# A change to a kernel

A Trainium2 kernel in raw Bass. Each change is traced through the code before it is run; then its result is given, and at the end why.

## The inputs

From the reference program:

~~~python
kernel_name = 'mk_flamingo_gated_d4_seqx_r4_6bbbd5'
~~~

The reference program's inputs, by name, type and shape:

~~~text
x: float32 [8, 256, 256]
ctx_1024: float32 [8, 77, 256]
mask_BxSxS2_bf1: bool [8, 256, 77]
g_xattn: float32 [4]
g_ffn: float32 [4]
L0_xattn_Wq: float32 [256, 256]
L0_xattn_bq: float32 [256]
L0_xattn_Wk: float32 [256, 256]
L0_xattn_bk: float32 [256]
L0_xattn_Wv: float32 [256, 256]
L0_xattn_bv: float32 [256]
L0_xattn_Wo: float32 [256, 256]
L0_xattn_bo: float32 [256]
L0_ffn_router_w: float32 [256, 8]
L0_ffn_router_b: float32 [8]
L0_ffn_sw1: float32 [256, 512]
L0_ffn_sb1: float32 [512]
L0_ffn_sw2: float32 [512, 256]
L0_ffn_sb2: float32 [256]
L0_ffn_rw1: float32 [8, 256, 512]
L0_ffn_rb1: float32 [8, 512]
L0_ffn_rw2: float32 [8, 512, 256]
L0_ffn_rb2: float32 [8, 256]
L1_xattn_Wq: float32 [256, 1024]
L1_xattn_Wkv: float32 [256, 2048]
L1_xattn_Wo: float32 [1024, 256]
L1_xattn_null_kv: float32 [2, 64]
L1_xattn_q_scale: float32 [64]
L1_xattn_k_scale: float32 [64]
L1_xattn_ln_in_g: float32 [256]
L1_xattn_ln_in_b: float32 [256]
L1_xattn_ln_ctx_g: float32 [256]
L1_xattn_ln_ctx_b: float32 [256]
L1_xattn_ln_out_g: float32 [256]
L1_xattn_ln_out_b: float32 [256]
L1_ffn_Wr: float32 [256, 8]
L1_ffn_br: float32 [8]
L1_ffn_W1: float32 [8, 256, 1024]
L1_ffn_b1: float32 [8, 1024]
L1_ffn_W2: float32 [8, 1024, 256]
L1_ffn_b2: float32 [8, 256]
L2_xattn_Wq: float32 [256, 1024]
L2_xattn_bq: float32 [1024]
L2_xattn_Wk: float32 [256, 1024]
L2_xattn_bk: float32 [1024]
L2_xattn_Wv: float32 [256, 1024]
L2_xattn_bv: float32 [1024]
L2_xattn_Wo: float32 [1024, 256]
L2_xattn_bo: float32 [256]
L2_ffn_gate_W: float32 [8, 256]
L2_ffn_gate_b: float32 [8]
L2_ffn_wi_W: float32 [1024, 256]
L2_ffn_wi_b: float32 [1024]
L2_ffn_wo_W: float32 [256, 1024]
L2_ffn_wo_b: float32 [256]
L2_ffn_lora_A: float32 [8, 4, 256]
L2_ffn_lora_B: float32 [8, 1024, 4]
L3_xattn_Wq: float32 [256, 256]
L3_xattn_bq: float32 [256]
L3_xattn_Wk: float32 [256, 256]
L3_xattn_bk: float32 [256]
L3_xattn_Wv: float32 [256, 256]
L3_xattn_bv: float32 [256]
L3_xattn_Wo: float32 [256, 256]
L3_xattn_bo: float32 [256]
L3_ffn_gate_w: float32 [8, 256]
L3_ffn_gate_bias: float32 [8]
L3_ffn_w1: float32 [8, 256, 256]
L3_ffn_w3: float32 [8, 256, 256]
L3_ffn_w2: float32 [8, 256, 256]
L3_ffn_sw1: float32 [512, 256]
L3_ffn_sw3: float32 [512, 256]
L3_ffn_sw2: float32 [256, 512]
~~~

## The kernel

This version passes the check below. Parts that the changes do not touch are left out, as marked.

~~~python
from contextlib import ExitStack
import concourse.bass as bass
import numpy as np
from concourse import mybir
F32 = mybir.dt.float32
# ... lines 6 to 11 stand in the diff
P = 128
NBATCH = 8
SEQ = 256
D = 256
DC = D // P
TOKENS = NBATCH * SEQ
TILES = TOKENS // P
TPB = SEQ // P
CTX = 77
# ... lines 21 to 28 left out
BLOCK = 256
BLOCKS = (2 * TOKENS + 8 * (BLOCK - 1)) // BLOCK
MARKS = 2 * BLOCKS + 1
# ... lines 32 to 47 left out
class Tally:
# ... lines 49 to 55 left out
    def value(self):
        return self.i * self.per + (self.base + self.k)
class Step:
# ... lines 59 to 62 left out
    def did(self, ins):
        self.t.add(ins)
    def then(self, ins):
        self.t.add(ins)
        self.engine.wait_ge(self.t.sem, self.t.value())
# ... lines 68 to 71 left out
def build(nc, dram, out, stages):
    with ExitStack() as whole:
# ... lines 74 to 81 left out
        def resident(name, shape, dt=F32):
            return whole.enter_context(nc.sbuf_tensor(name, shape, dt))
        psum = whole.enter_context(nc.psum_tensor("psum", [P, 8, BANK], F32))
        x = resident("residual", [P, TILES, D])
        ident = resident("identity", [P, P])
        half = resident("half", [P, TILES])
        zero = resident("zero", [P, 1])
        half32 = resident("half32", [P, TPB * HEADS])
        ctxT = resident("ctx_features", [P, DC, NBATCH * CTX])
        g_all = resident("g_all", [P, 8])
        tg = resident("tg", [P, 8])
        rank = resident("ranks", [P, TILES, 8])
        stats = resident("stats", [P, TILES, 6])
        mv = resident("mv", [P, TILES, 2])
        var = resident("var", [P, TILES])
# ... lines 97 to 103 stand in the diff
        homes.update(rows_room(nc, stages))
# ... lines 105 to 111 stand in the diff
            env["slots"] = nc.dram_tensor("slots", (2 * TOKENS + BLOCKS * BLOCK, D), F32, kind="Internal").ap()
        env["context_ready"] = False
        env["out"] = out
# ... lines 115 to 117 left out
        for (_, a), (_, f), following in zip(attentions, expert_layers, [n for kind, n in attentions[1:]] + [None]):
            with ExitStack() as pair:
                front = front_part(env, pair, f)
                with ExitStack() as scope:
                    attention_layer(env, scope, a, front)
                clear_semaphores()
                with ExitStack() as scope:
                    ffn_layer(env, scope, f, following, front)
# ... lines 126 to 136 left out
def shared_room(nc, stages):
    homes = {}
    for kind, n in stages:
# ... lines 140 to 149 left out
        elif cfg.get("routed"):
            hc = UNIT // P // (2 if cfg["act"] == "silu" else 1)
            takes = [[(f"{k}{q}", [P, hc, BLOCK], F32R) for k in ("hidden_h", "hidden_l") for q in range(2)]
                     + [(f"block_rows{q}", [P, BLOCK // P, D], F32) for q in range(2)]
# ... lines 154 to 160 stand in the diff
                     + [("w2h0", [P, UNIT // P, D], F32R)]]
        for rows in takes:
            with ExitStack() as room:
                for k, shape, dt in rows:
                    homes[name, k] = room.enter_context(nc.sbuf_tensor(f"{name}_{k}_home", shape, dt))
    return homes
def rows_room(nc, stages):
    homes = {}
    for kind, n in stages:
        cfg = (ATTN if kind == "a" else FFN)[n]
        with ExitStack() as room:
            homes[cfg["name"], "xT"] = room.enter_context(nc.sbuf_tensor(f"{cfg['name']}_xT_home", [P, DC, TOKENS], F32))
    return homes
# ... lines 174 to 179 left out
def rows_part(env, n, sb, xn, depth, bank, stated):
# ... lines 181 to 184 left out
    xT = env["homes"][name, "xT"]
    banks, places = depth
    sems = {k: env["sem"](f"{name}r_{k}") for k in (
        "loaded", "chain", "var_done", "rooted", "rstd_done", "once", "stats2", "x_normed", "x_turned", "x_out")}
# ... lines 189 to 195 left out
    def variance(dve, k, tiles):
        step = Step(dve, sems["chain"], base=k)
# ... lines 198 to 209 left out
    def invert(dve, k):
        dve.wait_ge(sems["rooted"], k + 1)
        nc.vector.reciprocal(rstd[:], rstd[:]).then_inc(sems["rstd_done"], 1)
    def normalise(dve, k, b):
# ... lines 214 to 216 left out
        for tile in range(b * TPB, (b + 1) * TPB):
            last = nc.vector.tensor_scalar(xn(tile), x[:, tile, :], mv[:, tile, 0:1], rstd[:, tile:tile + 1],
                                           ALU.subtract, ALU.mult)
# ... lines 220 to 278 left out
def context_part(env, n, sb, work, weights_loaded, rows):
    cfg = ATTN[n]
    nc, dram, psum, ident = env["nc"], env["dram"], env["psum"], env["ident"]
    name, hd, keys = cfg["name"], cfg["hd"], cfg["keys"]
    inner = HEADS * hd
    NC = inner // P
    keysT, values = (env["homes"][name, k] for k in ("keysT", "values"))
    own, rope = cfg["l2norm"], cfg["rope"]
    HALF = NBATCH // 2 * CTX
# ... lines 288 to 292 left out
    if own:
# ... lines 294 to 307 left out
        source = ctxnT
    else:
# ... lines 310 to 312 left out
        source = env["ctxT"]
# ... lines 314 to 327 left out
    sems = {k: env["sem"](f"{name}c_{k}") for k in (
        "early_in", "loaded", "null_in", "weights_in", "late_in", "chain", "cleared", "k_ready", "k_out", "v_ready", "v_out",
        "shaped", "bias_scaled", "cstats", "cvar_done", "crstd_done", "ctxn_done", "ctx_turned", "ctx_out", "squares",
        "squared", "rooted", "inverted", "k_normed", "kn_turned", "kn_out")}
# ... lines 332 to 579 left out
    def key_scales(dve):
        step = Step(dve, sems["chain"])
# ... lines 582 to 587 left out
    def narrow_keys(dve):
        step = Step(dve, sems["chain"])
# ... lines 590 to 592 left out
        wide = [P, NC * NBATCH, CTX]
# ... lines 594 to 602 left out
    def own_squares(dve, combine_to, combine_end):
        step = Step(dve, sems["chain"])
# ... lines 605 to 610 left out
        for b in range(NBATCH):
            dve.wait_ge(sems["rooted"], b + 1)
            nc.vector.reciprocal(rn[b % 3][:], rn[b % 3][:]).then_inc(sems["inverted"], 1)
# ... lines 614 to 653 left out
def emit_statistics(nc, dve, source, into, stats_done, var_done, rows=P, tiles=TILES, ready=False):
    stats, mv, var = into["stats"], into["mv"], into["var"]
    if not ready:
        for t in range(tiles):
            last = nc.vector.bn_stats(stats[0:rows, t, :], source[0:rows, t, :])
# ... lines 659 to 661 left out
        last = nc.vector.bn_aggr(mv[0:rows, t, :], stats[0:rows, t, :])
# ... lines 663 to 665 left out
def front_part(env, pair, n):
# ... lines 667 to 673 left out
    gate = env["tg"][:, 4 + n:5 + n]
    def sb(nm, shape, dt=F32):
        return pair.enter_context(nc.sbuf_tensor(f"{name}_{nm}", shape, dt))
    wr, rb = sb("wr", [P, DC, NR]), sb("rb", [P, E])
    logits = sb("logits", [P, TILES, E])
    xT = env["homes"][name, "xT"]
    loads = [(wr[:, :, 0:E + LR], dram[f"{name}_wr"]), (rb[:], dram[f"{name}_rb"].partition_broadcast(P))]
    if LR:
# ... lines 682 to 687 stand in the diff
        f["xn_ring"] = sb("xn", [P, 2, TPB, D])
        f["low_rank"] = sb("low_rank", [P, TILES, NR - E])
        xn = lambda b: f["xn_ring"][:, b % 2]
        HC = UNIT // P
        with ExitStack() as room:
            for s in range(2):
                f[f"w1raw{s}"] = room.enter_context(nc.sbuf_tensor(f"{name}_w1raw{s}", [P, DC, UNIT], F32))
                f[f"w2raw{s}"] = room.enter_context(nc.sbuf_tensor(f"{name}_w2raw{s}", [P, HC, D], F32))
                loads += [(f[f"w1raw{s}"][:], dram[f"{name}_w1"][s]), (f[f"w2raw{s}"][:], dram[f"{name}_w2"][s])]
        with ExitStack() as room:
            f["hl"] = room.enter_context(nc.sbuf_tensor(f"{name}_hl", [P, 2, HC, CHUNK], F32R))
# ... lines 699 to 713 left out
    sems = {k: env["sem"](f"{name}f_{k}") for k in (
        "loaded", "stored", "chain", "var_done", "rstd_done", "normed", "row_gated", "row_added", "turned", "staged",
        "routed", "logits_out")}
    step = {}
# ... lines 718 to 730 left out
    def variance(dve, b):
        chain = step.setdefault("chain", Step(dve, sems["chain"]))
        for tile in range(b * TPB, (b + 1) * TPB):
            last = nc.vector.bn_stats(stats[:, tile, :], x[:, tile, :])
        chain.then(last)
        for tile in range(b * TPB, (b + 1) * TPB):
            last = nc.vector.bn_aggr(mv[:, tile, :], stats[:, tile, :])
        chain.then(last)
# ... lines 739 to 743 left out
    def normalise(dve, b):
# ... lines 745 to 747 left out
        for h in range(TPB):
            tile = b * TPB + h
            last = nc.vector.tensor_scalar(xn(b)[:, h, :], x[:, tile, :], mv[:, tile, 0:1], rstd[:, tile:tile + 1],
                                           ALU.subtract, ALU.mult)
        last.then_inc(sems["normed"], 1)
    def gate_row(pool):
        pool.wait_ge(sems["loaded"], 16 * len(loads))
        nc.gpsimd.tensor_tensor(row[:], row[:], gate.to_broadcast([P, D]), ALU.mult).then_inc(sems["row_gated"], 1)
    def add_row(pool, b):
# ... lines 757 to 759 left out
        nc.gpsimd.tensor_tensor(x[:, tiles(b), :], x[:, tiles(b), :], row[:].unsqueeze(1).to_broadcast([P, TPB, D]),
# ... lines 761 to 782 left out
    def logits_out(dve, b, bank):
# ... lines 784 to 789 left out
        else:
            last = nc.vector.tensor_tensor(logits[:, tiles(b), :], made[:, :, 0:E],
                                           rb[:].unsqueeze(1).to_broadcast([P, TPB, E]), ALU.add)
# ... lines 793 to 795 left out
    f.update(load=load, store=store, variance=variance, power=power, normalise=normalise, turn=turn,
             turned_out=turned_out, route=route, logits_out=logits_out, turned_left=sems["staged"],
             logits_left=sems["logits_out"], gate_row=gate_row if row is not None else None, add_row=add_row)
    return f
def ffn_layer(env, scope, n, following, front):
    cfg = FFN[n]
    nc = env["nc"]
    def sb(name, shape, dt=F32):
        return scope.enter_context(nc.sbuf_tensor(f"{cfg['name']}_{name}", shape, dt))
    routed = cfg.get("routed", False)
    t = dict(front=front, last=following is None)
# ... lines 807 to 813 stand in the diff
        t["xh"], t["xl"] = (env["homes"][cfg["name"], k] for k in ("xh", "xl"))
        t["u3"] = sb("u3", [96, TOKENS], F32R)
    t["work"] = {"ctxnT": sb("spare", [P, DC * NBATCH * CTX])} if following is not None and own_follows(n) else {}
    r_sync, r_vector = (find_rows if routed else choose_low_rank)(env, scope, n, t)
    e_sync, e_gpsimd, e_tensor, e_scalar, e_vector, credits = (routed_experts if routed else experts)(env, scope, n, t)
    tables = (lambda name, shape, dt=F32: sb(f"c_{name}", shape, dt)) if routed else carve(
        front["xn_ring"][:].rearrange("p r t d -> p (r t d)"))
    if following is not None:
        rows = rows_part(env, following, tables, *t["rows_places"](ATTN[following]), t["stated"])
# ... lines 823 to 861 left out
class Choice:
    def __init__(self, env, n, sb, sems, logits):
        nc, E = env["nc"], FFN[n]["experts"]
        self.nc, self.sems, self.logits, self.rank = nc, sems, logits, env["rank"]
        self.a, self.b, self.c, self.oh1, self.oh2 = (sb(nm, [P, TILES, E]) for nm in ("ra", "rexp", "rc", "oh1", "oh2"))
        self.m1, self.m2 = sb("m1", [P, TILES]), sb("m2", [P, TILES])
    def over(self, v):
        return v.unsqueeze(2).to_broadcast([P, TILES, 8])
    def shift(self, dve, step):
        nc = self.nc
        step.then(nc.vector.tensor_reduce(self.m1[:], self.logits[:], AX.X, ALU.max))
        nc.vector.tensor_tensor(self.a[:], self.logits[:], self.over(self.m1[:]), ALU.subtract).then_inc(
            self.sems["shifted"], 1)
    def exponentials(self, act):
        act.wait_ge(self.sems["shifted"], 1)
        self.nc.scalar.activation(self.b[:], self.a[:], ACT.Exp).then_inc(self.sems["exped"], 1)
    def softmax_rows(self, dve, step, dst):
        nc = self.nc
        self.shift(dve, step)
        dve.wait_ge(self.sems["exped"], 1)
        step.then(nc.vector.tensor_reduce(self.m2[:], self.b[:], AX.X, ALU.add))
        step.then(nc.vector.reciprocal(self.m2[:], self.m2[:]))
        step.then(nc.vector.tensor_tensor(dst[:], self.b[:], self.over(self.m2[:]), ALU.mult))
    def first_largest(self, step, dst, values):
        nc = self.nc
        step.then(nc.vector.tensor_reduce(self.m1[:], values[:], AX.X, ALU.max))
        step.then(nc.vector.tensor_tensor(dst[:], values[:], self.over(self.m1[:]), ALU.is_equal))
        step.then(nc.vector.tensor_tensor(dst[:], dst[:], self.rank[:], ALU.mult))
        step.then(nc.vector.tensor_reduce(self.m2[:], dst[:], AX.X, ALU.max))
        step.then(nc.vector.tensor_tensor(dst[:], dst[:], self.over(self.m2[:]), ALU.is_equal))
    def second_largest(self, step, values, spare):
        step.then(self.nc.vector.scalar_tensor_tensor(spare[:], self.oh1[:], -HUGE, values[:], ALU.mult, ALU.add))
        self.first_largest(step, self.oh2, spare)
# ... lines 895 to 908 stand in the diff
    m2 = choose.m2
    thresholds, up_to = sb("thresholds", [P, E, 8]), sb("up_to", [P, E, E])
    block_index = sb("block_index", [P, BLOCKS, E])
    totals, scan, behind = (sb(nm, [P, TILES, E]) for nm in ("totals", "scan", "behind"))
    spread8 = sb("spread8", [P, E, 8])
    used, ends, starts = (sb(nm, [P, E]) for nm in ("used", "ends", "starts"))
# ... lines 915 to 925 stand in the diff
        t["slot_of"], unfilled = sb("slot_of", [P, 2 * BLOCKS], I32), sb("unfilled", [P, 2 * BLOCKS])
    t.update({k: sems[k] for k in ("rows_done", "blocks_done", "table_done", "slots_done")}, exponentials=choose.exponentials)
    def sync(sp):
        for dst, src in consts:
            sp.dma_start(dst, src).then_inc(sems["consts"], 16)
    def choose_two(dve, step):
        if n in (0, 3):
            choose.softmax_rows(dve, step, c)
            values = c
            if n == 3:
                step.then(nc.vector.tensor_tensor(b[:], c[:], rb[:].unsqueeze(1).to_broadcast([P, TILES, E]), ALU.add))
                values = b
        else:
            values = logits
        choose.first_largest(step, oh1, values)
        choose.second_largest(step, values, a)
# ... lines 942 to 958 stand in the diff
        step.then(nc.vector.tensor_copy(totals[:].rearrange("p t e -> p (t e)"),
                                        psum[:, 6, TILES * E:2 * TILES * E]))
        have, other, d = totals, scan, 1
        while d < TILES:
            step.did(nc.vector.tensor_copy(other[:, 0:d, :], have[:, 0:d, :]))
# ... lines 964 to 966 left out
        dve.wait_ge(sems["consts"], 16 * len(consts))
        step.then(nc.vector.tensor_tensor(spread8[:], counts.rearrange("p o e -> p e o").to_broadcast([P, E, 8]),
                                          thresholds[:], ALU.is_gt))
        step.then(nc.vector.tensor_reduce(used[:], spread8[:], AX.X, ALU.add))
        step.then(nc.vector.tensor_tensor(spread8[:], used[:].unsqueeze(1).to_broadcast(wide), up_to[:], ALU.mult))
        step.then(nc.vector.tensor_reduce(ends[:], spread8[:], AX.X, ALU.add))
        step.did(nc.vector.tensor_tensor(starts[:], ends[:], used[:], ALU.subtract))
        step.then(nc.vector.tensor_tensor(other[:], have[:], totals[:], ALU.subtract))
        step.then(nc.vector.tensor_tensor(other[:], other[:], psum[:, 6, 0:TILES * E].rearrange(
            "p (t e) -> p t e", e=E), ALU.add))
        step.then(nc.vector.scalar_tensor_tensor(other[:], starts[:].unsqueeze(1).to_broadcast(pairs), float(BLOCK),
                                                 other[:], ALU.mult, ALU.add))
        first = totals
        step.then(nc.vector.tensor_tensor(first[:], oh1[:], oh2[:], ALU.subtract))
# ... lines 981 to 988 stand in the diff
        nc.vector.tensor_scalar(t["block_expert"][:], expert_f[:], float(E - 1), None, ALU.min).then_inc(
            sems["blocks_done"], 1)
# ... lines 991 to 1006 stand in the diff
            some = slice(q * 8, q * 8 + 8)
            nc.vector.tensor_tensor(same_row[:, some, :], low_row[:, some].unsqueeze(2).to_broadcast([P, 8, P]),
# ... lines 1009 to 1018 stand in the diff
        step.then(nc.vector.tensor_scalar(wrapped[:], source[:], float(TOKENS), -float(TOKENS), ALU.is_ge, ALU.mult))
        nc.vector.tensor_tensor(t["token_of"][:], source[:], wrapped[:], ALU.add).then_inc(sems["table_done"], 1)
        if direct:
            step.then(nc.vector.tensor_tensor(unfilled[:], unfilled[:], env["pads"][:], ALU.mult))
            nc.vector.tensor_tensor(t["slot_of"][:], source[:], unfilled[:], ALU.add).then_inc(sems["slots_done"], 1)
    def vector(dve):
        step = Step(dve, sems["chain"])
# ... lines 1026 to 1031 stand in the diff
        if own_follows(n):
            t["ahead"]["normalise_start"](dve)
        decode_rows(dve, step)
    def count_chosen(pe):
        pe.wait_ge(sems["chosen"], 1)
        choice = oh1[:].rearrange("p t e -> p (t e)")
        nc.tensor.matmul(psum[:, 6, 0:TILES * E], before[:], choice, start=True, stop=True)
        nc.tensor.matmul(psum[:, 6, TILES * E:2 * TILES * E], ones[:], choice, start=True,
# ... lines 1040 to 1049 stand in the diff
    return sync, vector
def choose_low_rank(env, scope, n, t):
    cfg = FFN[n]
    nc = env["nc"]
    name, E = cfg["name"], cfg["experts"]
    def sb(nm, shape, dt=F32):
        return scope.enter_context(nc.sbuf_tensor(f"{name}_{nm}_sb", shape, dt))
    sems = {k: env["sem"](f"{name}_{k}") for k in ("chain", "shifted", "exped", "masked")}
    choose = Choice(env, n, sb, sems, t["front"]["logits"])
    um = t["um"] = sb("um", [P, TILES, 96])
    t.update(exponentials=choose.exponentials, masked=sems["masked"])
    def sync(sp):
        pass
    def vector(dve):
        step = Step(dve, sems["chain"])
        choose.softmax_rows(dve, step, choose.c)
        choose.first_largest(step, choose.oh1, choose.c)
        with_r = [P, TILES, E, cfg["lora"]]
        LR = E * cfg["lora"]
        for q in range(3):
            third = lambda v: v[:, :, q * LR:(q + 1) * LR].rearrange("p t (e r) -> p t e r", r=cfg["lora"])
            last = nc.vector.tensor_tensor(third(um), third(t["front"]["low_rank"]),
                                           choose.oh1[:].unsqueeze(3).to_broadcast(with_r), ALU.mult)
        last.then_inc(sems["masked"], 1)
    return sync, vector
def experts(env, scope, n, t):
    cfg = FFN[n]
    nc, dram, psum, x, ident, front = env["nc"], env["dram"], env["psum"], env["x"], env["ident"], t["front"]
    name, U = cfg["name"], cfg["units"]
    HC = UNIT // P
    xT, xh, xl, u3 = front["xT"], t["xh"], t["xl"], t["u3"]
    gate = env["tg"][:, 4 + n:5 + n]
    def sb(nm, shape, dt=F32):
        return scope.enter_context(nc.sbuf_tensor(f"{name}_{nm}_sb", shape, dt))
    home = lambda k: env["homes"][name, k]
    w1raw, w2raw = ([front[f"{k}raw{u}"] for u in range(U)] for k in ("w1", "w2"))
# ... lines 1086 to 1089 left out
    hh, hl = sb("hh", [P, 2, HC, CHUNK], F32R), front["hl"]
# ... lines 1091 to 1094 left out
    sems = {k: env["sem"](f"{name}x_{k}") for k in (
        "bias_in", "lora_in", "x_high", "x_low", "w1_high", "w1_low", "w2_high", "w2_low", "lora_high", "lora_low",
        "u_turned", "u_high", "u_low", "hidden", "product", "activated", "lowered", "added", "stated")}
# ... lines 1098 to 1200 left out
    def vector(dve):
        def low(out, whole, part, sem):
            nc.vector.tensor_tensor(out, whole, part.bitcast(F32), ALU.subtract).then_inc(sems[sem], 1)
# ... lines 1204 to 1255 left out
    t.update(operands_left=operands_left, banks_left=banks_left, stated=stated, rows_places=rows_places,
             slots_left=lambda sp: None)
# ... lines 1258 to 1265 left out
def routed_experts(env, scope, n, t):
    cfg = FFN[n]
    nc, dram, psum, x, ident = env["nc"], env["dram"], env["psum"], env["x"], env["ident"]
# ... lines 1269 to 1281 left out
    gate, zero = env["tg"][:, 4 + n:5 + n], env["zero"][:]
    BT = BLOCK // P
    DEPTH = 4 // per_expert
    ROWS_IN = 16 * BT
    own, direct = own_follows(n), t["direct"]
# ... lines 1287 to 1289 left out
    def sb(nm, shape, dt=F32):
        return scope.enter_context(nc.sbuf_tensor(f"{name}_{nm}_sb", shape, dt))
# ... lines 1292 to 1314 left out
            return (lambda tile: t["xn_all"][:, tile, :]), (4, None), lambda b: psum[:, b % 4, :]
# ... lines 1316 to 1328 left out
    sems = {k: env["sem"](f"{name}x_{k}") for k in (
        ["stated", "output_stored", *(f"row_in{s}" for s in range(DEPTH)), "turned", "turned_out", "hidden_out", "multiplied", "result_out",
         "combined", "silu_out", "rows_in0", "hid_ready", "w1_high", "w1_low", "w2_high", "w2_low",
         "block_low", "rounded", "lowered", "rows_in1", "stored0", "stored1"]
        + [f"{kind}_in{k}" for k in range(DEPTH * per_expert) for kind in "wb"] + [f"gathered{k}" for k in range(RING)])}
# ... lines 1334 to 1375 left out
    def sync(sp):
# ... lines 1377 to 1380 left out
        def weights(b, s, freed):
            expert = sp.value_load(t["block_expert"][0:1, bass.ds(b, 1)], min_val=0, max_val=cfg["experts"] - 1)
            units = [expert * per_expert + u for u in range(per_expert)]
            for u, unit in enumerate(units):
# ... lines 1385 to 1388 left out
                if freed and direct and not silu and u == per_expert - 1:
# ... lines 1390 to 1392 left out
        def biases(what, s):
            expert, units = what
            if b2_row:
                sp.dma_start(b2_row[s][:], dram[f"{name}_b2"][bass.ds(expert, 1), :].to_broadcast([P, D])).then_inc(
# ... lines 1397 to 1406 left out
        def body(b, i, s, ahead):
            what = weights(b + DEPTH, s, True) if ahead >= DEPTH else None
            if not direct:
# ... lines 1410 to 1415 left out
        if direct:
            for s in range(2):
                sp.wait_ge(sems[f"stored{s}"], 16 * BT * len(range(s, BLOCKS, 2)))
# ... lines 1419 to 1425 left out
    def slots_left(sp):
        for j in range(RING if direct else 2 * NBATCH, 2 * NBATCH):
# ... lines 1428 to 1430 left out
    def store_output(sp):
        for b in range(NBATCH):
            sp.wait_ge(sems["combined"], (b + 1) * 2 * TPB)
            if shared:
                sp.wait_ge(sems["result_out"], R0 + BLOCKS + max(0, b + 1 - len(HEAD)) + RESULT0)
            sp.dma_start(env["out"][b].rearrange("(h p) d -> p h d", p=P), x[:, batch_tiles(b), :]).then_inc(
                sems["output_stored"], 16)
# ... lines 1438 to 1443 stand in the diff
        def gather(b):
            if b >= 2:
                pool.wait_ge(sems["turned"], b - 1)
            for h in range(BT):
                column = t["token_of"][:, b * BT + h:b * BT + h + 1]
                nc.gpsimd.indirect_dma_start(block_rows[b % 2][:, h, :], None, xs,
                                             bass.IndirectOffsetOnAxis(ap=column, axis=0)).then_inc(
                                                 sems[f"rows_in{b % 2}"], 16)
        def scatter(b):
            pool.wait_ge(sems["result_out"], b + (R0 + 1 + RESULT0))
            for h in range(BT):
                column = t["slot_of"][:, b * BT + h:b * BT + h + 1]
                nc.gpsimd.indirect_dma_start(slots, bass.IndirectOffsetOnAxis(ap=column, axis=0),
                                             result[b % 2][:, h, :], None).then_inc(sems[f"stored{b % 2}"], 16)
        if direct:
            for b in range(4):
                gather(b)
            pool.wait_ge(t["slots_done"], 1)
            for b in range(BLOCKS):
                if b + 4 < BLOCKS:
# ... lines 1464 to 1469 left out
        for b in range(BLOCKS):
            gather(b)
        for s in range(2):
            pool.wait_ge(sems[f"stored{s}"], STORED0 + 16 * len(range(s, BLOCKS, 2)))
        rows = t["ahead"]["rows"] if t["ahead"] and t["ahead"]["between"] else None
# ... lines 1475 to 1629 left out
    def beside(dve, place):
# ... lines 1631 to 1653 left out
    def vector(dve):
# ... lines 1655 to 1658 left out
        def low(out, whole, part, sem):
            nc.vector.tensor_tensor(out[:], whole[:], part[:].bitcast(F32), ALU.subtract).then_inc(sems[sem], 1)
        def split_block(b, s):
            dve.wait_ge(sems["turned_out"], b + 1 + 2)
            nc.vector.tensor_tensor(block_l[s][:], turn_ps(s), block_h[s][:].bitcast(F32), ALU.subtract).then_inc(
# ... lines 1664 to 1729 left out
        if shared:
            dve.wait_ge(sems["result_out"], R0 + BLOCKS + RESULT0)
        combined = 0
        for k, b in enumerate(TAIL if silu else []):
            v0 = U0 + BLOCKS * per_expert + k * shared
            for u in range(shared):
                gated(dve, v0 + u, (v0 + u) % 2)
                if u == 0 and k:
                    dve.wait_ge(sems["result_out"], R0 + BLOCKS + k + RESULT0)
# ... lines 1739 to 1745 left out
        if silu:
            dve.wait_ge(sems["result_out"], R0 + BLOCKS + len(TAIL) + RESULT0)
            for j in range(combined, 2 * TILES):
                combine(j)
        for k, b in enumerate([] if silu else TAIL):
            shared_block(b, U0 + BLOCKS * per_expert + k * shared)
            if k:
                dve.wait_ge(sems["result_out"], R0 + BLOCKS + k + 1 + RESULT0)
# ... lines 1754 to 1762 left out
                ahead["rows"]["variance"](dve, j // 4 - 1, batch_tiles(j // 4 - 1))
# ... lines 1764 to 1778 left out
            ahead["rows"]["variance"](dve, NBATCH - 1, batch_tiles(NBATCH - 1))
            for b in range(NBATCH - 2, NBATCH):
                ahead["rows"]["normalise"](dve, b, b)
    UNITS, RESULTS = BLOCKS * per_expert + (len(HEAD) + len(TAIL)) * shared, BLOCKS + len(HEAD) + len(TAIL)
    def operands_left(engine):
        engine.wait_ge(sems["multiplied"], UNITS + MULTIPLIED0)
    def banks_left(pe):
        pe.wait_ge(sems["hidden_out"], UNITS * OUT + HIDDEN0)
        pe.wait_ge(sems["result_out"], RESULTS + RESULT0)
        pe.wait_ge(sems["block_low"], BLOCKS + 2)
    t.update(operands_left=operands_left, banks_left=banks_left, stated=stated, rows_places=rows_places,
             slots_left=slots_left)
# ... lines 1791 to 1800 left out
def attention_layer(env, scope, n, front):
# ... lines 1802 to 1805 left out
    NC = inner // P
    per_chunk = P // hd
    def sb(nm, shape, dt=F32):
        return scope.enter_context(nc.sbuf_tensor(f"{name}_{nm}_sb", shape, dt))
    t = dict(inner=inner, NC=NC, per_chunk=per_chunk)
    t["keysT"], t["values"], t["xT"] = (env["homes"][name, k] for k in ("keysT", "values", "xT"))
    t.update(query_weights(env, n))
    if not env["context_ready"]:
        with ExitStack() as part:
            first_rows_and_keys(env, part, n)
    with ExitStack() as part:
        attend(env, part, n, t, front)
def first_rows_and_keys(env, scope, n):
    nc, dram, psum, x, g_all = env["nc"], env["dram"], env["psum"], env["x"], env["g_all"]
    name = ATTN[n]["name"]
    half_way = NBATCH // 2
    def sb(name_, shape, dt=F32):
        return scope.enter_context(nc.sbuf_tensor(f"{name}_{name_}", shape, dt))
# ... lines 1824 to 1831 stand in the diff
    here = context_part(env, n, sb, {}, True, rows)
    weights = context_weights(env, n)
    batch_tiles = lambda b: slice(b * TPB, (b + 1) * TPB)
    with nc.Block() as block:
        @block.sync
        def _(sp):
# ... lines 1838 to 1848 left out
            sp.dma_start(before[:], dram["before"]).then_inc(sems["tables_in"], 16)
            sp.dma_start(ones[:], dram["ones"]).then_inc(sems["tables_in"], 16)
# ... lines 1851 to 1863 left out
        def _(pe):
# ... lines 1865 to 1877 left out
            nc.tensor.matmul(psum[:, 2, 0:P], ones[:], before[:], start=True, stop=True)
            nc.tensor.matmul(psum[:, 2, P:P + 1], before[:], ones[:, 0:1], start=True, stop=True).then_inc(
                sems["iota_made"], 1)
        @block.scalar
        def _(act):
# ... lines 1883 to 1888 left out
            nc.scalar.activation(counting[:], psum[:, 2, 0:P + 1], ACT.Copy).then_inc(sems["iota_out"], 1)
        @block.vector
        def _(dve):
# ... lines 1892 to 1902 left out
            step = Step(dve, sems["chain"])
            dve.wait_ge(sems["iota_out"], 1)
            step.did(nc.vector.tensor_scalar(marks[:], counting[:, 0:MARKS], float(P), None, ALU.mult))
# ... lines 1906 to 1913 stand in the diff
    name, hd, keys, inner, NC = cfg["name"], cfg["hd"], cfg["keys"], t["inner"], t["NC"]
    xT, keysT, values = t["xT"], t["keysT"], t["values"]
    rope, own, mask = cfg["rope"], cfg["l2norm"], cfg["mask"]
    small = hd == 16
    gate = tg[:, n:n + 1]
    HALF = HEADS // 2
# ... lines 1920 to 1925 left out
    def sb(nm, shape, dt=F32):
        return scope.enter_context(nc.sbuf_tensor(f"{name}_{nm}_sb", shape, dt))
# ... lines 1928 to 1930 left out
    shifted = None if own else [sb(f"shifted{i}", [P, HALF, keys]) for i in range(2)]
# ... lines 1932 to 1966 left out
    sems = {k: env["sem"](f"{name}l_{k}") for k in (
        "loaded", "made", "q_ready", "q_out", "q_done", "sq_ready", "sq_copied", "sq_turned", "sq_out", "q_inverted",
        "scored", "s_free", "chain", "shift", "exped", "probs", "turned", "pt_out", "multiplied", "att_out",
# ... lines 1970 to 2028 left out
    left_by = {"q": sems["q_out"], "square": sems["sq_copied"], "square_turned": sems["sq_out"], "values": sems["att_out"],
               "output": sems["y_out"], "rows": front["turned_left"], "logits": front["logits_left"]}
    def spare(kind, k):
        return psum[:, 6 + place[kind, k] % 2, :]
    def take_spare(pe, kind, k):
        before = place[kind, k] - 2
        if before >= 0:
            pe.wait_ge(left_by[uses[before][0]], uses[before][1] + 1)
# ... lines 2037 to 2040 left out
    NB_ = 2
    split = lambda v: v[:].rearrange("p (b h) k -> p b h k", b=NB_)
    wide = [P, NB_, HALF // NB_, keys]
    each = lambda v: v.rearrange("p (b h) -> p b h", b=NB_).unsqueeze(3).to_broadcast(wide)
    with nc.Block() as block:
# ... lines 2046 to 2172 left out
        def _(act):
# ... lines 2174 to 2196 left out
            def exps(g):
                act.wait_ge(sems["shift"], g + 1)
# ... lines 2199 to 2208 left out
                last.then_inc(sems["exped"], 1)
# ... lines 2210 to 2253 left out
        def add_row(pool, b):
# ... lines 2255 to 2257 left out
            nc.gpsimd.tensor_tensor(x[:, where, :], x[:, where, :],
                                    added_row[:].unsqueeze(1).to_broadcast([P, TPB, D]), ALU.add).then_inc(
# ... lines 2260 to 2270 left out
        if small:
            @block.gpsimd
            def _(pool):
                def shift(g):
                    pool.wait_ge(sems["topped"], g + 1)
                    dst = split(shifted[g % 2])
                    nc.gpsimd.tensor_tensor(dst, dst, each(top[g % 2][:]), ALU.subtract).then_inc(sems["shift"], 1)
# ... lines 2278 to 2281 left out
                for g in range(GROUPS + 2 * STEPS):
# ... lines 2283 to 2296 left out
                    nc.gpsimd.tensor_copy(inv_of[h % 2][:, tile, :, :],
                                          inv[g % 2][:].unsqueeze(2).to_broadcast([P, HALF, hd])).then_inc(
                                              sems["inv_spread"], 1)
        if own:
            def add_normed(pool, b):
# ... lines 2302 to 2307 left out
                nc.gpsimd.tensor_tensor(y_all[:, tiles, :], y_all[:, tiles, :],
                                        gain[:].unsqueeze(1).to_broadcast([P, TPB, D]), ALU.mult).then_inc(
# ... lines 2310 to 2315 left out
            def _(pool):
# ... lines 2317 to 2322 left out
                for h in range(2 * NBATCH):
# ... lines 2324 to 2326 left out
                    if h >= 2:
                        pool.wait_ge(sems["exped"], (h - 1) * TPB)
# ... lines 2329 to 2337 left out
        def _(dve):
            step = Step(dve, sems["chain"])
            def soft(g):
# ... lines 2341 to 2344 left out
                if g >= 2:
                    dve.wait_ge(sems["exped"], g - 1)
                if own:
# ... lines 2348 to 2350 left out
                    nc.vector.scalar_tensor_tensor(mx[:], mx[:], -1.0, qrn[hf][:, tile, :], ALU.mult, ALU.mult).then_inc(
                        sems["shift"], 1)
                    return
                dst, source = split(shifted[g % 2]), s4
                if mask:
# ... lines 2356 to 2359 left out
                    source = dst
                    nc.vector.tensor_tensor(dst, s4, row.unsqueeze(1).unsqueeze(1).to_broadcast(wide), op).then_inc(
# ... lines 2362 to 2368 left out
                nc.vector.tensor_tensor(dst, source, each(mx[:]), ALU.subtract).then_inc(sems["shift"], 1)
            def norm(g):
# ... lines 2371 to 2373 left out
                dve.wait_ge(sems["exped"], g + 1)
                step.then(nc.vector.tensor_reduce(total[:], p[:], AX.X, ALU.add))
                if small:
                    if g >= 2:
                        dve.wait_ge(sems["inv_spread"], g - 1)
                    nc.vector.reciprocal(inv[g % 2][:], total[:]).then_inc(sems["probs"], 1)
# ... lines 2380 to 2444 left out
            nc.vector.tensor_scalar(added_row[:], out_rows[:, 1, :] if own else bo[:], gate, None, ALU.mult).then_inc(
# ... lines 2446 to 2558 left out
def kernel(**inputs):
# ... lines 2560 to 2563 left out
    for name, v in layout(inputs).items():
        arrays[f"in_{name}"] = v
        dram[name] = nc.dram_tensor(f"in_{name}", v.shape, mybir.dt.from_np(v.dtype), kind="ExternalInput").ap()
# ... lines 2567 to 2569 left out
~~~

## The check

Each version is built for the chip and then run in the instruction-level simulator with its race detector on. The run must end, and the outputs must be finite and agree with the reference within bounds. A version can fail by a data race, a semaphore race, a deadlock, NaN or inf, wrong values, a read of memory that it has not written, or a refusal by the build. The simulator fills memory that was never written with NaN and refuses most reads of bytes that still belong to an earlier tile.

## Change 1, to the kernel above

~~~diff
--- before.py
+++ after.py
@@ -6,6 +6,7 @@
 F32R = mybir.dt.float32r
 U8 = mybir.dt.uint8
 I32 = mybir.dt.int32
+BF16 = mybir.dt.bfloat16
 ACT = mybir.ActivationFunctionType
 ALU = mybir.AluOpType
 AX = mybir.AxisListType
@@ -97,7 +98,7 @@
         rstd = resident("rstd", [P, TILES])
         before, ones = resident("before", [P, P]), resident("ones", [P, P])
         counting, marks = resident("counting", [P, P + 1]), resident("marks", [P, MARKS])
-        codes, pads = resident("codes", [P, 2 * TILES]), resident("pads", [P, 2 * BLOCKS])
+        position, pads = resident("position", [P, 1]), resident("pads", [P, 2 * BLOCKS])
         context_w = resident("context_w", [P, 4 * DC * D * 2])
         homes = shared_room(nc, stages)
         resident("arena", [P, ARENA])
@@ -105,7 +106,7 @@
         resident("rows_room", [P, DC * TOKENS])
         env = dict(nc=nc, context_w=context_w, homes=homes, dram=dram, sem=sem, psum=psum, x=x, ident=ident, half=half, zero=zero, half32=half32, ctxT=ctxT, tg=tg,
                    rank=rank, stats=stats, mv=mv, var=var, rstd=rstd, before=before, ones=ones, counting=counting,
-                   marks=marks, codes=codes, pads=pads)
+                   marks=marks, position=position, pads=pads)
         if any(kind == "f" and FFN[n].get("routed") for kind, n in stages):
             env["normed_x"] = nc.dram_tensor("normed_x", (TOKENS, D), F32, kind="Internal").ap()
             env["sorted_y"] = nc.dram_tensor("sorted_y", (BLOCKS * BLOCK, D), F32, kind="Internal").ap()
@@ -154,7 +155,7 @@
                      + [(f"w1{k}{q}", [P, DC, UNIT], F32R) for k in "hl" for q in range(2)]
                      + [(f"w2{k}{q}", [P, hc, D], F32R) for k in "hl" for q in range(2)],
                      ([("ctx", [CTX, NBATCH, D], F32)] if own_follows(n) else [])
-                     + [("at_least", [P, 2 * TILES, MARKS], F32)]]
+                     + [("coded", [P, 2 * TILES, 2, 2 * BLOCKS], BF16)]]
         else:
             takes = [[(k, [P, DC, TOKENS], F32R) for k in ("xh", "xl")]
                      + [(f"w1{k}{q}", [P, DC, UNIT], F32R) for k in "hl" for q in range(2)]
@@ -682,6 +683,9 @@
         loads += [(wr[:, :, E + q * LR:E + (q + 1) * LR], dram[f"{name}_wr"][:, :, E:E + LR]) for q in (1, 2)]
     f = dict(logits=logits, rb=rb, xT=xT)
     if routed:
+        with ExitStack() as room:
+            f["same_row"] = room.enter_context(nc.sbuf_tensor(f"{name}_same_row", [P, 2 * TILES, P], BF16))
+            f["in_column"] = room.enter_context(nc.sbuf_tensor(f"{name}_in_column", [P, 2 * TILES, 2 * BLOCKS], BF16))
         f["xn_all"] = sb("xn_all", [P, TILES, D])
         xn = lambda b: f["xn_all"][:, b * TPB:(b + 1) * TPB, :]
     else:
@@ -807,7 +811,7 @@
     if routed:
         t["xn_all"] = front["xn_all"]
         t["gates"] = sb("gates", [P, TILES, cfg["experts"]])
-        t["rows"] = sb("rows", [P, 2 * TILES], I32) if n != 1 else None
+        t["rows"] = sb("rows", [P, 2 * TILES], I32)
         t["chosen_gates"] = sb("chosen_gates", [P, 2, TILES])
         t["block_expert"] = sb("block_expert", [P, BLOCKS], I32)
     else:
@@ -895,14 +899,14 @@
 def find_rows(env, scope, n, t):
     cfg = FFN[n]
     nc, dram, psum, tg = env["nc"], env["dram"], env["psum"], env["tg"]
-    before, ones, counting, marks, codes = (env[k] for k in ("before", "ones", "counting", "marks", "codes"))
+    before, ones, counting, marks, position = (env[k] for k in ("before", "ones", "counting", "marks", "position"))
     name, E = cfg["name"], cfg["experts"]
     gate = tg[:, 4 + n:5 + n]
     gates, logits, rb = t["gates"], t["front"]["logits"], t["front"]["rb"]
     def sb(nm, shape, dt=F32):
         return scope.enter_context(nc.sbuf_tensor(f"{name}_{nm}_sb", shape, dt))
     sems = {k: env["sem"](f"{name}_{k}") for k in (
-        "consts", "chain", "shifted", "exped", "coded", "same", "summed", "table_done", "slots_done", "chosen", "counted",
+        "consts", "chain", "shifted", "exped", "placed", "coded", "tiled", "same", "summed", "table_done", "slots_done", "chosen", "counted",
         "rows_done", "blocks_done")}
     choose = Choice(env, n, sb, sems, logits)
     a, b, c, oh1, oh2 = choose.a, choose.b, choose.c, choose.oh1, choose.oh2
@@ -915,11 +919,11 @@
     past = sb("past", [P, BLOCKS, E])
     expert_f, rows_f = sb("expert_f", [P, BLOCKS]), sb("rows_f", [P, 2, TILES])
     consts = [(thresholds[:], dram["thresholds"]), (up_to[:], dram["up_to"]), (block_index[:], dram["block_index"])]
-    low_row = sb("low_row", [P, 2 * TILES])
-    reached, sums = sb("reached", [P, 2 * TILES]), sb("sums", [P, MARKS])
+    low_row, column = sb("low_row", [P, 2 * TILES], I32), sb("column", [P, 2 * TILES], I32)
+    sums = sb("sums", [P, 4 * BLOCKS])
     source, wrapped = sb("source", [P, 2 * BLOCKS]), sb("wrapped", [P, 2 * BLOCKS])
-    at_least = env["homes"][name, "at_least"]
-    same_row = t["xn_all"][:].rearrange("p t d -> p (t d)").rearrange("p (j r) -> p j r", r=P)
+    coded, same_row, in_column = env["homes"][name, "coded"], t["front"]["same_row"], t["front"]["in_column"]
+    wide = [P, 2 * TILES, 2 * BLOCKS]
     t["token_of"] = sb("token_of", [P, 2 * BLOCKS], I32)
     direct = t["direct"] = n == 1
     if direct:
@@ -942,17 +946,18 @@
         nc.vector.tensor_tensor(oh1[:], oh1[:], oh2[:], ALU.add).then_inc(sems["chosen"], 1)
         dve.wait_ge(sems["chosen"], 1)
         t["beside"](dve, "chosen")
-        if n == 1:
-            choose.shift(dve, step)
-            dve.wait_ge(sems["exped"], 1)
-            step.then(nc.vector.tensor_tensor(c[:], b[:], oh1[:], ALU.mult))
-            step.then(nc.vector.tensor_reduce(m2[:], c[:], AX.X, ALU.add))
-            step.then(nc.vector.reciprocal(m2[:], m2[:]))
-            step.then(nc.vector.tensor_tensor(a[:], c[:], choose.over(m2[:]), ALU.mult))
-        else:
+        if n != 1:
             step.then(nc.vector.tensor_tensor(a[:], c[:], oh1[:], ALU.mult))
-        step.did(nc.vector.tensor_scalar(gates[:], a[:], gate, None, ALU.mult))
+            step.did(nc.vector.tensor_scalar(gates[:], a[:], gate, None, ALU.mult))
         t["beside"](dve, "gates")
+    def chosen_softmax(dve, step):
+        choose.shift(dve, step)
+        dve.wait_ge(sems["exped"], 1)
+        step.then(nc.vector.tensor_tensor(c[:], b[:], oh1[:], ALU.mult))
+        step.then(nc.vector.tensor_reduce(m2[:], c[:], AX.X, ALU.add))
+        step.then(nc.vector.reciprocal(m2[:], m2[:]))
+        step.then(nc.vector.tensor_tensor(a[:], c[:], choose.over(m2[:]), ALU.mult))
+        step.then(nc.vector.tensor_scalar(gates[:], a[:], gate, None, ALU.mult))
     def place_rows(dve, step):
         pairs, wide = [P, TILES, E], [P, E, E]
         dve.wait_ge(sems["counted"], 1)
@@ -981,8 +986,7 @@
         for k, choice in enumerate((first, oh2)):
             step.then(nc.vector.tensor_tensor(have[:], other[:], choice[:], ALU.mult))
             step.then(nc.vector.tensor_reduce(rows_f[:, k, :], have[:], AX.X, ALU.add))
-        if not direct:
-            nc.vector.tensor_copy(t["rows"][:], rows_f[:].rearrange("p k t -> p (k t)")).then_inc(sems["rows_done"], 1)
+        nc.vector.tensor_copy(t["rows"][:], rows_f[:].rearrange("p k t -> p (k t)")).then_inc(sems["rows_done"], 1)
         step.then(nc.vector.tensor_tensor(past[:], block_index[:], ends[:].unsqueeze(1).to_broadcast([P, BLOCKS, E]),
                                           ALU.is_ge))
         step.then(nc.vector.tensor_reduce(expert_f[:], past[:], AX.X, ALU.add))
@@ -991,16 +995,16 @@
         t["beside"](dve, "rows")
         return first, have
     def invert_rows(dve, step):
-        wide = [P, 2 * TILES, MARKS]
-        rows = rows_f[:].rearrange("p k t -> p (k t)")
-        step.then(nc.vector.tensor_tensor(at_least[:], rows.unsqueeze(2).to_broadcast(wide),
-                                          marks[:].unsqueeze(1).to_broadcast(wide), ALU.is_ge))
-        step.then(nc.vector.tensor_reduce(reached[:], at_least[:], AX.X, ALU.add))
-        step.did(nc.vector.scalar_tensor_tensor(low_row[:], reached[:], -float(P), rows, ALU.mult, ALU.add))
-        nc.vector.tensor_tensor(at_least[:], at_least[:], codes[:].unsqueeze(2).to_broadcast(wide), ALU.mult).then_inc(
+        dve.wait_ge(sems["rows_done"], 1)
+        step.did(nc.vector.tensor_scalar(low_row[:], t["rows"][:], P - 1, None, ALU.bitwise_and))
+        step.then(nc.vector.tensor_scalar(column[:], t["rows"][:], 7, None, ALU.arith_shift_right))
+        nc.vector.tensor_tensor(in_column[:], column[:].unsqueeze(2).to_broadcast(wide),
+                                counting[:, 0:2 * BLOCKS].unsqueeze(1).to_broadcast(wide), ALU.is_equal).then_inc(
+                                    sems["placed"], 1)
+        dve.wait_ge(sems["placed"], 1)
+        nc.vector.tensor_scalar(coded[:, :, 0, :], in_column[:], position[:], None, ALU.mult).then_inc(
             sems["coded"], 1)
         t["beside"](dve, "reached")
-        dve.wait_ge(sems["chain"], step.t.value())
         for q in range(4):
             if q == 2:
                 t["beside"](dve, "half_same")
@@ -1009,10 +1013,16 @@
                                     counting[:, 0:P].unsqueeze(1).to_broadcast([P, 8, P]), ALU.is_equal).then_inc(
                                         sems["same"], 1)
         t["beside"](dve, "same")
+    def code_tiles(pool):
+        pool.wait_ge(sems["placed"], 1)
+        nc.gpsimd.tensor_tensor(coded[:, :, 1, :], in_column[:],
+                                marks[:, 0:2 * TILES].unsqueeze(2).to_broadcast(wide), ALU.mult).then_inc(
+                                    sems["tiled"], 1)
+    t["code_tiles"] = code_tiles
     def decode_rows(dve, step):
         dve.wait_ge(sems["summed"], 1)
-        step.then(nc.vector.tensor_copy(sums[:], psum[:, 7, 0:MARKS]))
-        step.then(nc.vector.tensor_tensor(source[:], sums[:, 0:MARKS - 1], sums[:, 1:MARKS], ALU.subtract))
+        step.then(nc.vector.tensor_copy(sums[:], psum[:, 7, 0:4 * BLOCKS]))
+        step.then(nc.vector.tensor_tensor(source[:], sums[:, 0:2 * BLOCKS], sums[:, 2 * BLOCKS:], ALU.add))
         if direct:
             step.did(nc.vector.tensor_scalar(unfilled[:], source[:], 0.0, None, ALU.is_equal))
         step.then(nc.vector.tensor_scalar(source[:], source[:], -1.0, 0.0, ALU.add, ALU.max))
@@ -1026,6 +1036,8 @@
         choose_two(dve, step)
         first, spare = place_rows(dve, step)
         invert_rows(dve, step)
+        if n == 1:
+            chosen_softmax(dve, step)
         for k, choice in enumerate((first, oh2)):
             step.then(nc.vector.tensor_tensor(spare[:], gates[:], choice[:], ALU.mult))
             step.then(nc.vector.tensor_reduce(t["chosen_gates"][:, k, :], spare[:], AX.X, ALU.add))
@@ -1040,10 +1052,12 @@
                          stop=True).then_inc(sems["counted"], 1)
     def sum_codes(pe):
         pe.wait_ge(sems["coded"], 1)
+        pe.wait_ge(sems["tiled"], 1)
         for j in range(2 * TILES):
             if j % 8 == 0:
                 pe.wait_ge(sems["same"], j // 8 + 1)
-            last = nc.tensor.matmul(psum[:, 7, 0:MARKS], same_row[:, j, :], at_least[:, j, :], start=(j == 0),
+            last = nc.tensor.matmul(psum[:, 7, 0:4 * BLOCKS], same_row[:, j, :],
+                                    coded[:, j, :, :].rearrange("p a m -> p (a m)"), start=(j == 0),
                                     stop=(j == 2 * TILES - 1))
         last.then_inc(sems["summed"], 1)
     t.update(count_chosen=count_chosen, sum_codes=sum_codes)
@@ -1438,6 +1452,7 @@
         sp.wait_ge(sems["output_stored"], 16 * NBATCH)
     t["store_output"] = store_output
     def gpsimd(pool):
+        t["code_tiles"](pool)
         if own:
             t["ahead"]["normalise_power"](pool)
         pool.wait_ge(t["table_done"], 1)
@@ -1824,8 +1839,7 @@
     sems = {k: env["sem"](f"{name}s_{k}") for k in ("stated", "tables_in", "iota_made", "iota_out", "chain", "ctx_in", "wk_in", "wv_in", "ident_in", "rank_in",
                                                     "gates_in", "made", "tanhed")}
     x_in = [env["sem"](f"{name}s_x_in{b}") for b in range(NBATCH)]
-    before, ones, counting, marks, codes = (env[k] for k in ("before", "ones", "counting", "marks", "codes"))
-    position = sb("position", [P, 1])
+    before, ones, counting, marks, position = (env[k] for k in ("before", "ones", "counting", "marks", "position"))
     xn = sb("xn", [P, TILES, D])
     rows = rows_part(env, n, sb, lambda tile: xn[:, tile, :], (2, None), lambda b: psum[:, b % 2, :],
                      lambda dve, tiles: dve.wait_ge(sems["stated"], tiles))
@@ -1906,8 +1920,6 @@
             step.then(nc.vector.tensor_scalar(position[:], counting[:, P:P + 1], 1.0, None, ALU.add))
             step.then(nc.vector.tensor_scalar(env["pads"][:], marks[:, 0:2 * BLOCKS], float(2 * TOKENS - 1), position[:],
                                               ALU.add, ALU.add))
-            step.then(nc.vector.tensor_scalar(codes[:], counting[:, 0:2 * TILES], float(P), position[:], ALU.mult, ALU.add))
-            step.then(nc.vector.tensor_scalar(counting[:, 0:P], counting[:, 0:P], -float(P), None, ALU.add))
 def attend(env, scope, n, t, front):
     cfg = ATTN[n]
     nc, dram, psum, x, ident, tg = env["nc"], env["dram"], env["psum"], env["x"], env["ident"], env["tg"]
~~~

### Trace

1. The hunks in order.
- Header: the `BF16` alias.
- Residents and `env`: `codes` [P,32] becomes `position` [P,1].
- Homes: `at_least` [P,32,47] F32 becomes `coded` [P,32,2,46] BF16.
- `front_part`: `same_row` [P,32,128] and `in_column` [P,32,46], both BF16, are placed in a room closed before `xn_all`.
- `ffn_layer`: `rows` I32 now exists for n == 1 too.
- `find_rows` setup: semaphores `placed` and `tiled`; I32 `low_row` and `column`; `sums` of 92 columns; an outer `wide`.
- `choose_two`: the n == 1 softmax moves to `chosen_softmax`.
- `place_rows`: `rows` is always copied and `rows_done` always raised.
- `invert_rows`, `code_tiles`, `decode_rows`: new arithmetic, one new gpsimd instruction, and bank 7 columns 0:92.
- `vector`: `chosen_softmax` after `invert_rows` when n == 1.
- `sum_codes`: a wait on `tiled`, and BF16 operands.
- `gpsimd`: `code_tiles` comes first.
- First layer: the local `position` and the last two table operations go.

2. Constants: TOKENS = 2048, TILES = 16, so 2*TILES = 32. BLOCKS = (4096 + 2040)//256 = 23, 2*BLOCKS = 46, MARKS = 47, 4*BLOCKS = 92. Slots run 0..5887, so `column` = slot >> 7 is 0..45, inside 46 columns. 92 fp32 columns are 368 bytes of one bank.

3. Who writes the tables? `counting` copies bank 2, from `ones` by `before` and `before` by `ones[:, 0:1]`. The old formulas fix the content: `marks = counting*P`, `position = counting[:, P:P+1] + 1`, and codes of tile*128 + position. Hence `counting[:, m]` = m and `position[p]` = p+1. The deleted last line subtracted P from `counting`. The old comparison was `low_row = row - P*reached`, with `reached` = column+1, giving -128..-1 against that shifted table. The new `low_row` is row & 127, 0..127, against the unshifted table. Both ends moved together. `counting[:, 0:46]` gives 0..45 for `column`, which also needs the shift gone.

4. Does `position` still become ready? It is written under `step.then`, then read by `pads` under `step.then`. Removing the two later instructions leaves a chain ending in a wait. `position` is now resident, so it outlives `first_rows_and_keys`, and the later Block reads that name through `env`.

5. The numbers by hand. Pair j, token row p, slot s: `in_column[p,j,s>>7]` = 1. Half 0 of `coded` holds p+1 (1..128); half 1 holds `marks[j]` = 128*j (0, 128, 2048 for j = 16, 3968 for j = 31). BF16 has eight significant bits: 1..128 fit, and 128*j with j ≤ 31 needs five. The 0/1 masks are exact. The PE accumulates in fp32, and each (r, m) receives at most one contribution per half. `source` = sums[0:46] + sums[46:92] = 128*j + p + 1, the old code. An empty slot gives 0, which `is_equal 0.0` still tests. The subtraction of neighbouring marks is properly replaced by an addition.

6. Are the operands legal? Both matmul operands are BF16; the moving view `p a m -> p (a m)` is 92 adjacent elements. `bitwise_and` and `arith_shift_right` act on int32 in and out with integer immediates; the Trainium skill says bit-vector mode passes raw bits and takes a raw immediate. `is_equal` of an int32 stream with an fp32 one: streams are converted to fp32, exact below 2^24. `position[:]` is an fp32 pointer scalar over a BF16 stream, which keeps its own dtype. GpSimd touches SBUF only. No reduction writes BF16.

7. Vector ordering in `invert_rows`. `rows` is written by the copy with `.then_inc(sems["rows_done"], 1)`, then `dve.wait_ge(sems["rows_done"], 1)`. `low_row` uses `did`, `column` uses `then`, whose wait counts both, so the removed `chain` wait before the q loop is covered. `in_column` raises `placed`, awaited before the `coded` half 0 write. On n == 1 `rows_done` is a new increment, met once by the vector queue.

8. Pool ordering. `code_tiles` waits `placed` ≥ 1, writes `coded[:, :, 1, :]` and raises `tiled`. Vector writes `coded[:, :, 0, :]`: byte runs of 92 at stride 184, disjoint. The PE waits `coded`, `tiled`, and `same` 1..4 at j = 0, 8, 16, 24. So `summed` follows every write and read of `coded`, `same_row` and `in_column`, and `table_done` follows `summed`. Gathers and hidden units after that cannot overtake Pool.

9. Does the overlay in `xn_all` hit live data? `same_row` is 8192 bytes and `in_column` 2944, total 11136, inside the 16384 of `xn_all`. The old view covered all 16384. The new `in_column` write comes before the "reached" call, a little earlier than the old first write there. Normalised rows are read by the turn and the `normed_x` store during attention, whose Block ends and whose semaphores are cleared before `ffn_layer`. Routing reads `logits`. Nothing printed in the expert layer reads the old content.

10. Does `coded` fit its home? 32*2*46*2 = 5888 bytes against 6016 for `at_least`, at the same start, from `invert_rows` to `summed`, as before. No new neighbour is touched.

11. The moved softmax. After `place_rows`, `oh1` still holds the sum (`first` goes into `totals`); `logits` is not written; a, b, c, m1, m2 are not used by placing. `shift` uses `then` before its subtraction; `gates` ends with `step.then`, before `spare = gates * choice`. Data are sound.

12. Could the later `shifted` stall the Scalar queue? `exponentials` waits `shifted` ≥ 1, now raised for n == 1 after `beside` at "gates", "rows", "reached", "half_same" and "same". A `beside` waiting for Scalar work queued behind `exponentials` would close a cycle. The bodies of `beside` and of the Scalar stream are left out, so this stays open. The printed part has none: PE's `sum_codes` needs only vector and Pool, and `chosen_softmax` precedes `decode_rows`.

13. Could Pool's new first wait stall? `placed` needs only vector work through `counted` by PE. `normalise_power` now follows it; the vector calls `normalise_start` only after `invert_rows`, so no printed wait runs backwards. `wide` in `place_rows` is a local that shadows the outer one only there.

14. Weighing. The riskiest new access is Pool's write of `coded` half 1, closed by `pe.wait_ge(sems["tiled"], 1)`. Arithmetic, footprints and waits close. The one residual is a deadlock through the left-out `beside` and Scalar order on n == 1. The forecast is a pass.

Verdict before the run: it passes the check (chance of passing: 77 in 100).

### Result

The version passed the check.

## Why change 1 passed

A near version failed with a data race:

~~~text
RaceCondition: Single-core race (core 0)
READ(f1_gates) without proper synchronization with prior op WRITE(f1_gates) which is DVE instruction #1053, but this READ is only synchronized with DVE instructions through #1052.
Prior Instruction I-11006 : DVE TensorScalarPtr wait:S[f1_chain]>=42 out=[dt.float32@f1_gates_set:[[128, 128], [1, 128]]] in=[dt.float32@f1_ra_sb_set:[[128, 128], [1, 128]], dt.float32@tg_set+5:[[8, 128], [1, 1]]] op0=AluOpType.mult reverse0=False op1=AluOpType.bypass reverse1=False apply_transpose=False is_tensor_scalar_addr=False is_scalar_tensor_tensor=False is_tensor_tensor_scan=False negate_second_output=False  update:S[f1_chain]++1
[cut]
~~~

From that version to this one:

~~~diff
--- before.py
+++ after.py
@@ -958,5 +958,5 @@
         step.then(nc.vector.reciprocal(m2[:], m2[:]))
         step.then(nc.vector.tensor_tensor(a[:], c[:], choose.over(m2[:]), ALU.mult))
-        step.did(nc.vector.tensor_scalar(gates[:], a[:], gate, None, ALU.mult))
+        step.then(nc.vector.tensor_scalar(gates[:], a[:], gate, None, ALU.mult))
     def place_rows(dve, step):
         pairs, wide = [P, TILES, E], [P, E, E]
~~~

The pass rests on data and waits that line up, and the tightest spot is the moved softmax for `n == 1`. `chosen_softmax` now runs directly before the loop whose first operation is `nc.vector.tensor_tensor(spare[:], gates[:], choice[:], ALU.mult)`. Both are vector instructions, and a write followed by a read of `gates` needs a wait between them: the Trainium skill (VectorE page) says the per-instruction DRAIN does not make a same-engine read after write safe.

`step.then(nc.vector.tensor_scalar(gates[:], a[:], gate, None, ALU.mult))` supplies it, because `then` counts the increment and waits on `value()`.

The near version had `step.did` there. Its message names the write as DVE instruction #1053, I-11006, on `f1_gates`, while the read is synchronized only through #1052. The reading instruction is cut off; it is likely that `spare` product.

In the passing kernel the same `did` sat in `choose_two`, and the many `step.then` waits of `place_rows` and `invert_rows` covered it before the read. The move took that distance away, so `then` had to replace `did`.

On a chip. No chip run of this version is shown, and a pass in the simulator leaves that open.

The trace in hindsight. The forecast was right. Step 11 decided it: "`gates` ends with `step.then`, before `spare = gates * choice`" is the line the near version lacks. Step 14 instead named Pool's write of `coded` half 1 as the riskiest access.

Step 13 is false in "`placed` needs only vector work through `counted` by PE": for `n in (0, 3)`, `softmax_rows` also waits for `exped` from Scalar, and `place_rows` waits for the `consts` DMAs. The sizes 8192 + 2944 = 11136, 5888 and 6016 recount correctly.

Step 12's doubt about the left-out `beside` and Scalar order is settled by the result: no deadlock. Step 9's view of the expert layer also rested partly on left-out lines.

To carry over. When a block of vector instructions moves next to the reader of its result, check that a final `did` becomes `then`, since the waits that covered it in the old place no longer lie between.
